# A change to a kernel

A Trainium2 kernel in raw Bass. Each change is traced through the code before it is run; then its result is given, and at the end why.

## The inputs

From the reference program:

~~~python
kernel_name = 'mk_gnn_resnorm_d1_gnn_r8_9aa351'
~~~

The reference program's inputs, by name, type and shape:

~~~text
x: float32 [4096, 512]
src: int32 [131072]
dst: int32 [131072]
edge_attr_8: float32 [131072, 8]
L0_gnn_Wq: float32 [512, 512]
L0_gnn_bq: float32 [512]
L0_gnn_Wk: float32 [512, 512]
L0_gnn_bk: float32 [512]
L0_gnn_Wv: float32 [512, 512]
L0_gnn_bv: float32 [512]
L0_gnn_Wo: float32 [512, 512]
L0_gnn_bo: float32 [512]
L0_gnn_ln1_g: float32 [512]
L0_gnn_ln1_b: float32 [512]
L0_gnn_ln2_g: float32 [512]
L0_gnn_ln2_b: float32 [512]
L0_gnn_W1: float32 [512, 1024]
L0_gnn_b1: float32 [1024]
L0_gnn_W2: float32 [1024, 512]
L0_gnn_b2: float32 [512]
~~~

## The kernel

This version passes the check below. Parts that the changes do not touch are left out, as marked.

~~~python
from contextlib import ExitStack
import concourse.bass as bass
from concourse import mybir
F32 = mybir.dt.float32
BF16 = mybir.dt.bfloat16
I32 = mybir.dt.int32
I16 = mybir.dt.int16
ALU = mybir.AluOpType
ACT = mybir.ActivationFunctionType
AX = mybir.AxisListType
P = 128
HEADS = 8
# ... lines 13 to 18 stand in the diff
PAIRS = GROUP // 2
PEEL = 5
RING = 3
FRONT = PEEL * GROUP
PAD_BIAS = -3.0e38
# ... lines 24 to 26 left out
SEED = float(0x5F3759DF - (1 << 31))
WHOLE = 12582912.0
NO_COL = 1 << 20
def layer_kernel(nc, x, src, dst, edge_bias, Wq, bq, Wk, bk, Wv, bv, Wo, bo, ln1_g, ln1_b,
                 ln2_g, ln2_b, W1, b1, W2, b2, out):
    L, C = x.shape
    E = src.shape[0]
    HID = W1.shape[1]
    D = C // HEADS
    NT = L // P
    KT = C // P
    HT = HID // P
    HI = L // LO
    COLS = E // P
    STEPS = COLS // STREAMS
    SPI = STEPS // NT
    TB = COLS // P
    RPP = L // P
    NAREA = (E // GROUP + 6 * L) // PEEL
    NBLK = NAREA * PEEL
    SH = SUB * HEADS
    FOLD = P // SH
# ... lines 49 to 55 stand in the diff
    records = nc.dram_tensor("records", [NBLK * GROUP, REC], F32, kind="Internal").ap()
    row_info = nc.dram_tensor("row_info", [L, 4], F32, kind="Internal").ap()
    row_key = nc.dram_tensor("row_key", [L], F32, kind="Internal").ap()
    rows_ranked = nc.dram_tensor("rows_ranked", [L, 4], F32, kind="Internal").ap()
    n_groups = nc.dram_tensor("n_groups", [1, NT + 1], I32, kind="Internal").ap()
    q_rows = nc.dram_tensor("q_rows", [L, C], F32, kind="Internal").ap()
    x_rows = nc.dram_tensor("x_rows", [L, 2 * C], F32, kind="Internal").ap()
    kv = nc.dram_tensor("kv", [L, 2 * C], F32, kind="Internal").ap()
    blocks = records.rearrange("(n g) r -> n (g r)", g=GROUP)
    areas = records.rearrange("(n g) r -> n (g r)", g=FRONT)
    with ExitStack() as ctx:
        def sb(name, shape, dt=F32):
            return ctx.enter_context(nc.sbuf_tensor(name, shape, dt))
        def sem(name):
            return ctx.enter_context(nc.semaphore(name))
        HALF = GROUP * 2 * C
        region_a = sb("region_a", [P, RING * HALF])
        KV = [region_a[:, r * HALF:(r + 1) * HALF].rearrange("p (s c) -> p s c", s=GROUP) for r in range(RING)]
        pos_a = [0]
        def early(words):
            v = region_a[:, pos_a[0]:pos_a[0] + words]
            pos_a[0] += words
            return v
        edge_sb = early(COLS * HEADS)
        src_f, hi_f, lo_f = (early(COLS) for _ in range(3))
# ... lines 81 to 89 stand in the diff
        used_early = pos_a[0]
        assert used_early <= RING * HALF
        region_b = sb("region_b", [P, KT * C + KT * HID + HT * C])
        Wqkv = region_b[:, 0:3 * KT * C].rearrange("p (w k n) -> p w k n", w=3, k=KT)
        keys_all = region_b[:, 3 * KT * C:3 * KT * C + L]
        Wo_sb = region_b[:, 0:KT * C].rearrange("p (k n) -> p k n", k=KT)
        W1_sb = region_b[:, KT * C:KT * C + KT * HID].rearrange("p (k n) -> p k n", k=KT)
        W2_sb = region_b[:, KT * C + KT * HID:].rearrange("p (k n) -> p k n", k=HT)
        REGION_C = 17536
        region_c = sb("region_c", [P, REGION_C])
        pos_c = [0]
        def part(words):
# ... lines 102 to 121 stand in the diff
        info_w = part(4 * LO)[0:HI, :].rearrange("h (l w) -> h l w", w=4)
        iota_f = part(P)
        key_col, rank_f = part(RPP), part(RPP)
        rank_i = part(RPP).bitcast(I32)
        info_sb = part(RPP * 4).rearrange("p (j w) -> p j w", w=4)
        rec_w = [part(STREAMS * REC).rearrange("p (s r) -> p s r", s=STREAMS) for _ in range(2)]
        rank_w, base_w = part(STREAMS), part(STREAMS)
        used_sort = pos_c[0]
        pos_c[0] = 0
        row_q = part(2 * C)
        rec_all = part(4 * FRONT * REC).rearrange("p (s r) -> p s r", r=REC)
        x_w = part(2 * C)
        acc, turned_in, turned_out = part(C), part(C), part(C)
        att, z2n = turned_in, turned_in
        attT, z2T = turned_out, turned_out
        s_w, z2, out_w = part(C), part(C), part(C)
        th, hT = part(HID // 2), part(HID)
        prods = part(GROUP * C).rearrange("p (s c) -> p s c", s=GROUP)
        vw = part(GROUP * C).rearrange("p (s c) -> p s c", s=GROUP)
        scT_sb, vT_sb = part(2 * P), part(C)
        assert max(used_sort, pos_c[0]) <= REGION_C
# ... lines 143 to 153 stand in the diff
        ng_i = sb("ng_i", [NT, 1], I32)
        ln1_cols = sb("ln1_cols", [P, 2, KT])
        ln2_cols = sb("ln2_cols", [P, 2, KT])
        b1_col = sb("b1_col", [P, HT])
        b1_half = sb("b1_half", [P, HT])
# ... lines 159 to 168 left out
        row_x = sb("row_x", [P, 1], I32)
        page = sb("page", [P, 1])
        past = sb("past", [P, 1])
        area_i = sb("area_i", [P, 1], I32)
        cols = [sb(f"cols{r}", [P, GROUP], I32) for r in range(RING)]
        out_idx = sb("out_idx", [P, 1], I32)
        sc = sb("sc", [P, GROUP + 1, HEADS])
        pr = sb("pr", [P, GROUP + 2, HEADS])
# ... lines 177 to 185 stand in the diff
        vT_ps, acc_ps = bank[1], bank[7]
# ... lines 187 to 193 stand in the diff
            phase1_pe weights2 q_loaded xb_ready xb_loaded cols_ready row_ready prods_a prods_b scT_ready
            scT_sb_ready sc_summed sc_ready p_ready v_pair0 v_pair1 v_pair2 v_pair3 summed0 summed1 summed2 summed3 landed0 landed1 landed2 landed3 vT_sb_ready acc_ready acc_taken
            att_ready att_turned
            att_sb wo_done z2_ready z2_turned z2_sb h_done0 h_done1 h_act0 h_act1 h_ready0 h_ready1 y_done y_taken out_ready out_sent consts_c
            s_ready quiet restarted pool_held dve_held sp_held""".split()
        S = {n: sem(n) for n in names}
        SRCB = [S["srcb0"], S["srcb1"]]
# ... lines 201 to 209 left out
        block = ctx.enter_context(nc.Block())
        def load_count(eng, t):
            return eng.value_load(n_groups[0:1, bass.ds(t, 1)], min_val=3, max_val=NBLK)
# ... lines 213 to 222 left out
        def _(sp):
            sp.dma_start(int_a, src.rearrange("(p c) -> p c", p=P)).then_inc(S["src_loaded"], 16)
            sp.dma_start(dst_i, dst.rearrange("(p c) -> p c", p=P)).then_inc(S["edges_loaded"], 16)
            sp.dma_start(edge_sb, edge_bias.rearrange("(p c) h -> p (c h)", p=P)).then_inc(S["edges_loaded"], 16)
            sp.wait_ge(S["pad_ready"], 3)
            flat = records.rearrange("(n p k) r -> n p (k r)", p=P, k=PADN)
            for n in range(flat.shape[0]):
                sp.dma_start(flat[n], pad_rec[:, :, :].rearrange("p k r -> p (k r)")).then_inc(S["table_cleared"], 16)
# ... lines 231 to 237 stand in the diff
                for to, (g, b) in ((ln1_cols, (ln1_g, ln1_b)), (ln2_cols, (ln2_g, ln2_b))):
                    sp.dma_start(to[:, 0, :], g.rearrange("(k p) -> p k", p=P)).then_inc(S["weights_loaded"], 16)
                    sp.dma_start(to[:, 1, :], b.rearrange("(k p) -> p k", p=P)).then_inc(S["weights_loaded"], 16)
                sp.dma_start(b1_col[:, :], b1.rearrange("(k p) -> p k", p=P)).then_inc(S["weights_loaded"], 16)
            sp.wait_ge(S["turned_sb"], 2)
            for to, of in ((srcT, qx_row), (hiT, kv_row)):
                sp.dma_start(to.rearrange("(b c) e -> c b e", c=P),
                             of.bitcast(I16)[:, 0:COLS].rearrange("p (b e) -> p b e", b=TB)).then_inc(S["turned_out"], 16)
            sp.wait_ge(S["info_ready"], 1)
            sp.dma_start(row_info.rearrange("(h l) w -> h (l w)", h=HI),
                         info_w[:, :, :].rearrange("h l w -> h (l w)")).then_inc(S["info_out"], 16)
            sp.dma_start(row_key.rearrange("(h l) -> h l", h=HI), key_w[:, :]).then_inc(S["info_out"], 16)
            sp.wait_ge(S["info_out"], 32)
            sp.dma_start(info_sb[:, :, :], row_info.rearrange("(p j) w -> p j w", p=P)).then_inc(S["keys_loaded"], 16)
            sp.dma_start(key_col[:, :], row_key.rearrange("(p j) -> p j", p=P)).then_inc(S["keys_loaded"], 16)
            sp.dma_start(keys_all, row_key.rearrange("(a n) -> a n", a=1).broadcast_to([P, L])).then_inc(S["keys_loaded"], 16)
            sp.wait_ge(S["turned_out"], 32)
            chunk = srcT.rearrange("(s c) e -> s (c e)", c=STREAMS)
            chunk_hi = hiT.rearrange("(s c) e -> s (c e)", c=STREAMS)
# ... lines 257 to 263 stand in the diff
            with tiles(sp) as it:
                sp.wait_ge(S["xb_ready"], it + 1)
                sp.dma_start(x_rows[bass.ts(it, P), :], xb_row).then_inc(S["x_out"], 16)
                for j in range(2, SPI):
                    load_chunks(it * SPI + j, j % 2)
                with sp.If(it < NT - 1):
                    nxt = nc.s_assert_within(it + 1, 1, NT - 1, skip_runtime_bounds_check_because="the If has it < NT - 1")
                    nxt = sp.snap(nxt)
                    sp.wait_ge(S["z1_ready"], it + 1)
                    sp.dma_start(x_in, x[bass.ts(nxt, P), :]).then_inc(S["x_loaded"], 16)
                    for b in range(2):
                        load_chunks(nxt * SPI + b, b)
                sp.wait_ge(S["qkv_sb"], it * 3 + 3)
                sp.sem_inc(S["sp_held"], 1)
                sp.dma_start(q_rows[bass.ts(it, P), :], qx_row[:, 0:C]).then_inc(S["qkv_out"], 16)
                sp.dma_start(kv[bass.ts(it, P), :], kv_row).then_inc(S["qkv_out"], 16)
# ... lines 280 to 321 left out
        def _(pool):
# ... lines 323 to 325 left out
            pool.iota(iota_i[:, :], pattern=[[1, P]], base=0, channel_multiplier=0).then_inc(S["consts_a"], 1)
            pool.iota(part_i[:, :], pattern=[[0, 1]], base=0, channel_multiplier=1).then_inc(S["consts_a"], 1)
            pool.iota(rid_i[:, :], pattern=[[1, LO]], base=0, channel_multiplier=LO).then_inc(S["consts_a"], 1)
            pool.memset(pad_rec[:, :, 0:HEADS], PAD_BIAS).then_inc(S["pad_ready"], 1)
            pool.memset(pad_rec[:, :, HEADS:HEADS + 1].bitcast(I32), NO_COL).then_inc(S["pad_ready"], 1)
            pool.memset(pad_rec[:, :, HEADS + 1:REC], 0.0).then_inc(S["pad_ready"], 1)
# ... lines 332 to 340 stand in the diff
                    hold(S["pos_ready"], it * SPI + j + 1)
                    hold(S["rec_ready"], it * SPI + j + 1)
                    for s in range(STREAMS):
                        pool.indirect_dma_start(records, bass.IndirectOffsetOnAxis(ap=pos_i[j % 2][:, s:s + 1], axis=0),
                                                rec_w[j % 2][:, s, :], None).then_inc(SCAT[j % 2], 16)
            pool.wait_ge(S["rank_ready"], 1)
            for j in range(RPP):
                pool.indirect_dma_start(rows_ranked, bass.IndirectOffsetOnAxis(ap=rank_i[:, j:j + 1], axis=0),
                                        info_sb[:, j, :], None).then_inc(S["ranked"], 16)
            for h in range(2):
                pool.wait_ge(SCAT[h], 16 * STREAMS * STEPS // 2)
            pool.wait_ge(S["qkv_out"], 32 * NT)
# ... lines 353 to 358 left out
            names = "groups now ring side off page_left late pages since n_resets n_late n_row n_sent count".split()
            groups, now, ring, side, off, page_left, late, pages, since, n_resets, n_late, n_row, n_sent, count = (
                pool.alloc_register(f"pool_{name}") for name in names)
            for r in (groups, ring, side, off, late, pages, since, n_resets, n_late, n_row, n_sent):
                pool.reg_mov(r, 0)
            pool.reg_mov(now, 1)
            def take_rows(to, of):
                pool.tensor_copy(to, of).then_inc(S["row_ready"], 1)
                pool.reg_add(n_row, n_row, 1)
                hold(S["row_ready"], pool.snap(n_row))
            def load_tile(u):
                pool.indirect_dma_start(rec_all[:, u * FRONT:(u + 1) * FRONT, :].rearrange("p s r -> p (s r)"), None, areas,
                                        bass.IndirectOffsetOnAxis(ap=row_w[:, 1:2].bitcast(I32), axis=0)).then_inc(S["rec_loaded"], 16)
                pool.indirect_dma_start(row_q[:, u * C:(u + 1) * C], None, q_rows,
                                        bass.IndirectOffsetOnAxis(ap=row_w[:, 0:1].bitcast(I32), axis=0)).then_inc(S["q_loaded"], 16)
            def load_x(u):
                take_rows(row_x[:, :], tile_row(u)[:, 0:1])
                pool.indirect_dma_start(x_w, None, x_rows, bass.IndirectOffsetOnAxis(ap=row_x[:, 0:1], axis=0)).then_inc(S["xb_loaded"], 16)
            def send():
                pool.indirect_dma_start(out, bass.IndirectOffsetOnAxis(ap=out_idx[:, 0:1], axis=0), out_w, None).then_inc(S["out_sent"], 16)
            def tile_row(u):
                return row_all[:, u, :].rearrange("p a w -> p (a w)").bitcast(I32)
            def late_page(t):
                take_rows(row_l[:, :].bitcast(I32), tile_row(bass.ds(t, 1)))
                with pool.If(pool.snap(pages) > 0):
                    pool.tensor_scalar(page[:, :], page[:, :], 1.0, None, ALU.add).then_inc(S["row_ready"], 1)
# ... lines 385 to 389 left out
                pool.tensor_scalar(past[:, :], row_l[:, 2:3], page[:, 0:1], float(NAREA - 1), ALU.is_le, ALU.mult).then_inc(S["row_ready"], 1)
                pool.reg_add(n_row, n_row, 1)
                hold(S["row_ready"], pool.snap(n_row))
                pool.tensor_scalar(area_i[:, :], row_l[:, 1:2].bitcast(I32), page[:, 0:1], past[:, 0:1], ALU.add, ALU.max).then_inc(S["row_ready"], 1)
# ... lines 394 to 396 left out
                def load(at):
                    pool.indirect_dma_start(rec_all[:, at * FRONT:(at + 1) * FRONT, :].rearrange("p s r -> p (s r)"), None, areas,
                                            bass.IndirectOffsetOnAxis(ap=area_i[:, 0:1], axis=0)).then_inc(S["more_loaded"], 16)
# ... lines 400 to 418 left out
            def gathers(r):
# ... lines 420 to 425 left out
                for s in range(GROUP):
                    if s and s % 2 == 0:
                        hold(V_READY[s // 2], now)
                    pool.indirect_dma_start(KV[r][:, s, :], None, kv, bass.IndirectOffsetOnAxis(ap=cols[r][:, s:s + 1], axis=0),
                                            bounds_check=L - 1, oob_is_err=False).then_inc(KVS[r][s // 2], 16)
                pool.reg_mov(ring, (r + 1) % RING)
            def between(t):
# ... lines 433 to 439 left out
                with pool.If(t < NT - 1):
# ... lines 441 to 443 left out
                    with pool.If(pool.snap(side) > 0):
# ... lines 445 to 447 left out
                    pool.reg_mov(count, load_count(pool, coming))
                pool.nop()
            take_rows(row_w[:, :].bitcast(I32), tile_row(slice(0, 1)))
            load_tile(0)
            pool.reg_mov(count, load_count(pool, 0))
            with tiles(pool) as t:
                n = pool.snap(count, min_val=3, max_val=NBLK)
                pool.reg_mov(off, pool.snap(pool.snap(side) * FRONT))
# ... lines 456 to 474 left out
                pool.reg_mov(side, pool.snap(pool.snap(side) * -1 + 1))
# ... lines 476 to 478 left out
            load_x(slice(NT - 1, NT))
# ... lines 480 to 484 left out
        def _(act):
            for i, to in enumerate((qx_row, kv_row)):
                for b0 in range(0, TB, 4):
                    w = min(4, TB - b0) * P
                    act.wait_ge(S["turned"], i * ((TB + 3) // 4) + b0 // 4 + 1)
                    last = act.copy(to.bitcast(I16)[:, b0 * P:b0 * P + w], bank[2 * i + b0 // 4][:, 0:w])
                last.then_inc(S["turned_sb"], 1)
            act.wait_ge(S["consts_c"], 2)
            act.wait_ge(S["edges_loaded"], 32)
            act.wait_ge(S["weights_loaded"], 16 * 13)
            act.wait_ge(S["info_ready"], 1)
            with tiles(act) as it:
                def table(j):
                    st = it * SPI + j
                    act.wait_ge(S["counted1"], st + 1)
                    act.wait_ge(S["g_done"], st)
                    act.copy(table_sb, count_ps).then_inc(S["table_ready"], 1)
                def fill(j):
                    st = it * SPI + j
                    act.wait_ge(SCAT[j % 2], (it * (SPI // 2) + j // 2) * 16 * STREAMS)
                    act.copy(rec_w[j % 2][:, :, 0:HEADS],
                             edge_sb[:, bass.ds(st * (STREAMS * HEADS), STREAMS * HEADS)].rearrange("p (s h) -> p s h", s=STREAMS)
                             )
                    act.copy(rec_w[j % 2][:, :, HEADS:HEADS + 1].rearrange("p s o -> p (s o)").bitcast(I32),
                             dst_i[:, bass.ds(st * STREAMS, STREAMS)]).then_inc(S["rec_ready"], 1)
                act.wait_ge(S["stats1"], it + 1)
                act.activation(std[:, :], mv[:, 1:2], ACT.Sqrt, bias=eps_t[:, :]).then_inc(S["std1"], 1)
                table(0)
                fill(0)
                act.wait_ge(S["z1_turned"], it + 1)
                for c in range(KT):
                    last = act.activation(zT1[:, c * P:(c + 1) * P], turn_ps[:, c * P:(c + 1) * P], ACT.Identity,
                                          bias=ln1_cols[:, 1, c:c + 1], scale=ln1_cols[:, 0, c:c + 1])
                last.then_inc(S["z1_sb"], 1)
                for j in range(1, SPI):
                    table(j)
                    fill(j)
                act.wait_ge(S["qkv_out"], it * 32)
                for w, to in enumerate((qx_row[:, 0:C], kv_row[:, 0:C], kv_row[:, C:2 * C])):
                    act.wait_ge(S["qkv_done"], it * 3 + w + 1)
                    act.activation(to, qkv_ps[w][:, :], ACT.Copy, scale=SCALE if w == 0 else 1.0).then_inc(S["qkv_sb"], 1)
            act.drain()
            act.mul(b1_half[:, :], b1_col[:, :], 0.5).then_inc(S["phase1_act"], 1)
            act.drain()
            act.preload_act_table(ACT.Exp)
            act.wait_ge(S["ng_out"], 16)
            groups, now, at, count, older = (act.alloc_register(f"act_{n}") for n in ("groups", "now", "at", "count", "older"))
            act.reg_mov(older, 0)
            act.reg_mov(groups, 0)
# ... lines 534 to 550 left out
            def weigh():
                v_part = region_a[:, bass.ds(act.snap(at, min_val=0, max_val=(RING - 1) * HALF), HALF)].rearrange("p (s c) -> p s c", s=GROUP)
                for s in range(SUB):
                    if s % 2 == 0:
                        act.wait_ge(SUMMED[s // 2], now)
                    for hd in range(HEADS):
                        of = slice(hd * D, (hd + 1) * D)
                        last = act.activation(vw[:, s, of], v_part[:, s, C + hd * D:C + (hd + 1) * D], ACT.Copy, scale=pr[:, s + 1, hd:hd + 1])
# ... lines 559 to 563 left out
            def turn_z2(k):
                act.wait_ge(S["z2_turned"], k + 1)
                for c in range(KT):
                    last = act.activation(z2T[:, c * P:(c + 1) * P], turn_ps[:, c * P:(c + 1) * P], ACT.Identity,
                                          bias=ln2_cols[:, 1, c:c + 1], scale=ln2_cols[:, 0, c:c + 1])
                last.then_inc(S["z2_sb"], 1)
            def hidden(k, a):
# ... lines 571 to 575 left out
                for c in range(HT // 2):
                    ps = h_ps[a][:, c * P:(c + 1) * P]
                    half_b = b1_half[:, a * HT // 2 + c:a * HT // 2 + c + 1]
                    act.activation(th[:, c * P:(c + 1) * P], ps, ACT.Tanh, bias=half_b, scale=0.5)
                    last = act.activation(hT[:, a * HID // 2 + c * P:a * HID // 2 + (c + 1) * P], ps, ACT.Identity, bias=half_b, scale=0.5)
# ... lines 581 to 607 left out
            with tiles(act) as t:
                act.reg_mov(count, load_count(act, t))
                body(t, None)
                with act.Fori(1, act.snap(count, min_val=3, max_val=NBLK)) as i:
# ... lines 612 to 621 left out
        def _(dve):
            def hold(semaphore, value):
                dve.wait_ge(semaphore, value)
                dve.sem_inc(S["dve_held"], 1)
            dve.wait_ge(S["consts_a"], 3)
            dve.tensor_copy(iota_f[:, :], iota_i[:, :])
# ... lines 628 to 641 stand in the diff
            dve.tensor_scalar(triT[:, :], iota_f[:, :], part_f[:, 0:1], None, ALU.is_gt)
            dve.wait_ge(S["src_loaded"], 16)
            dve.tensor_copy(src_f, int_a)
            dve.tensor_scalar(int_b, int_a, LO.bit_length() - 1, None, ALU.arith_shift_right)
            dve.drain()
            dve.tensor_copy(hi_f, int_b)
            dve.drain()
            dve.tensor_scalar(int_b, int_a, LO - 1, None, ALU.bitwise_and)
# ... lines 650 to 652 left out
            dve.drain().then_inc(S["keys_ready"], 1)
            def one_hots(b, c0):
                dve.tensor_tensor(hi_oh[b][:, :, :], hi_f[:, bass.ds(c0, STREAMS)].unsqueeze(2).broadcast_to([P, STREAMS, HI]),
                                  iota_f[:, 0:HI].unsqueeze(1).broadcast_to([P, STREAMS, HI]), ALU.is_equal)
                return dve.tensor_tensor(lo_oh[b][:, :, :], lo_f[:, bass.ds(c0, STREAMS)].unsqueeze(2).broadcast_to([P, STREAMS, LO]),
                                         iota_f[:, 0:LO].unsqueeze(1).broadcast_to([P, STREAMS, LO]), ALU.is_equal)
            with dve.Fori(0, STEPS // 2) as i:
                for b in range(2):
# ... lines 661 to 667 stand in the diff
            dve.tensor_scalar(deg_i[:, :], deg[:, :], float(GROUP - 1), None, ALU.add)
            dve.drain()
            dve.tensor_scalar(nb_i[:, :], deg_i[:, :], GROUP.bit_length() - 1, None, ALU.arith_shift_right)
            dve.drain()
            dve.tensor_scalar(width[:, :], nb_i[:, :], 1.0 / PEEL, (3.0 - PEEL) / PEEL, ALU.mult, ALU.add)
            dve.drain()
            dve.tensor_scalar(width[:, :], width[:, :], WHOLE, WHOLE, ALU.add, ALU.subtract)
            dve.drain()
            dve.tensor_scalar(width[:, :], width[:, :], 1.0, None, ALU.add)
            dve.drain()
            dve.tensor_tensor_scan(cum[:, :], ones_lo[:, :], width[:, :], 0.0, ALU.mult, ALU.add)
            dve.drain()
            dve.tensor_copy(offs[:, :], cum[:, LO - 1:LO]).then_inc(S["prefix_in"], 1)
            dve.tensor_tensor(blk[:, :], cum[:, :], width[:, :], ALU.subtract)
            dve.drain()
            dve.wait_ge(S["prefix_out"], 1)
            dve.tensor_scalar(blk[:, :], blk[:, :], turn_ps[0:HI, 0:1], None, ALU.add)
            dve.drain()
            dve.tensor_scalar(start_tab[:, 0, :], blk[:, :], float(FRONT), None, ALU.mult)
            dve.drain()
            for s in range(1, STREAMS):
                dve.tensor_tensor(start_tab[:, s, :], start_tab[:, s - 1, :], hist[:, s - 1, :], ALU.add)
                dve.drain()
            dve.tensor_copy(info_w[:, :, 0].bitcast(I32), rid_i[:, :])
            dve.tensor_copy(info_w[:, :, 1].bitcast(I32), blk[:, :])
            dve.tensor_copy(info_w[:, :, 2], width[:, :])
            dve.tensor_copy(info_w[:, :, 3], nb_i[:, :])
            dve.tensor_scalar(key_w[:, :], nb_i[:, :], 2047.0, float(L), ALU.min, ALU.mult)
            dve.drain()
            dve.tensor_tensor(key_w[:, :], key_w[:, :], rid_f[:, :], ALU.subtract)
            dve.drain().then_inc(S["info_ready"], 1)
# ... lines 699 to 706 stand in the diff
                    st = it * SPI + j
# ... lines 708 to 726 stand in the diff
                    dve.wait_ge(SCAT[b], (it * (SPI // 2) + j // 2) * 16 * STREAMS)
                    dve.tensor_tensor(pos_i[b][:, :], base_w[:, :], rank_w[:, :], ALU.add).then_inc(S["pos_ready"], 1)
                dve.wait_ge(S["x_loaded"], it * 16 + 16)
                dve.bn_stats(stats[:, :], x_in)
                dve.drain()
                dve.bn_aggr(mv[:, 0:2], stats[:, :]).then_inc(S["stats1"], 1)
                dve.wait_ge(S["x_out"], it * 16)
                dve.tensor_tensor(xb_row[:, 0:C], x_in, bo_all, ALU.add)
                dve.tensor_tensor(xb_row[:, C:2 * C], x_in, b2_all, ALU.add).then_inc(S["xb_ready"], 1)
                step(0)
                dve.wait_ge(S["std1"], it + 1)
                dve.reciprocal(rstd[:, 0:1], std[:, :])
                dve.drain()
                dve.wait_ge(S["z1_turned"], it)
                dve.tensor_scalar(z1, x_in, mv[:, 0:1], rstd[:, 0:1], ALU.subtract, ALU.mult).then_inc(S["z1_ready"], 1)
                step(1)
                dve.tensor_scalar(greater, keys_all, key_col[:, bass.ds(it, 1)], 0.0, ALU.is_gt, ALU.add,
                                  accum_out=rank_f[:, bass.ds(it, 1)])
                for j in range(2, SPI):
# ... lines 746 to 754 left out
            dve.wait_ge(S["qkv_out"], 32 * NT)
            groups, now, at, was, off, front, page_left, late, count, q_at, older, oldest, sent = (dve.alloc_register(f"dve_{n}") for n in (
                "groups", "now", "at", "was", "off", "front", "page_left", "late", "count", "q_at", "older", "oldest", "sent"))
# ... lines 758 to 764 left out
            def slots(reg):
                return region_a[:, bass.ds(dve.snap(reg, min_val=0, max_val=(RING - 1) * HALF), HALF)].rearrange("p (s c) -> p s c", s=GROUP)
            def heads(ap):
                return ap.rearrange("p (h d) -> p h d", h=HEADS)
            def products():
                q = row_q[:, bass.ds(dve.snap(q_at, min_val=0, max_val=C), C)]
                kv_in = slots(at)
                dve.wait_ge(S["scT_ready"], groups)
                for pair in range(PAIRS):
                    of = slice(2 * pair, 2 * pair + 2)
                    dve.wait_ge(LANDED[pair], now)
                    last = dve.tensor_tensor(prods[:, of, :], kv_in[:, of, 0:C],
                                             q.unsqueeze(1).broadcast_to([P, 2, C]), ALU.mult)
                    if pair % 2:
                        last.then_inc(PRODS[pair // 2], 1)
            def weigh():
                kv_in = slots(was)
                dve.wait_ge(S["p_ready"], groups)
                for s in range(SUB, GROUP, 2):
                    dve.wait_ge(SUMMED[s // 2], groups)
                    dve.tensor_tensor(vw[:, s:s + 2, :].rearrange("p s (h d) -> p s h d", h=HEADS),
                                      kv_in[:, s:s + 2, C:2 * C].rearrange("p s (h d) -> p s h d", h=HEADS),
                                      pr[:, s + 1:s + 3, :].unsqueeze(3).broadcast_to([P, 2, HEADS, D]),
                                      ALU.mult).then_inc(V_READY[s // 2], 1)
            def add_sum():
                dve.wait_ge(S["acc_ready"], groups)
                dve.tensor_tensor(acc, acc, acc_ps[:, :], ALU.add).then_inc(S["acc_taken"], 1)
                dve.drain()
            def scale(of):
                return dve.tensor_tensor(heads(acc), heads(of), pr[:, 0, :].unsqueeze(2).broadcast_to([P, HEADS, D]), ALU.mult)
            def add_weights():
                dve.tensor_tensor(pr[:, GROUP + 1, :], l_run[:, :], pr[:, 0, :], ALU.mult)
# ... lines 797 to 800 left out
            def finish(k):
# ... lines 802 to 807 left out
                dve.tensor_tensor(heads(att), heads(acc), l_inv[:, :].unsqueeze(2).broadcast_to([P, HEADS, D]), ALU.mult).then_inc(S["att_ready"], 1)
            def softmax(bias):
# ... lines 810 to 814 left out
                dve.tensor_tensor(sc[:, :, :], sc[:, :, :], m_run[:, :].unsqueeze(1).broadcast_to([P, GROUP + 1, HEADS]),
                                  ALU.subtract).then_inc(S["sc_ready"], 1)
                dve.drain()
            def silu(k, a):
                of = slice(a * HID // 2, (a + 1) * HID // 2)
                dve.wait_ge(H_ACT[a], k)
                dve.scalar_tensor_tensor(hT[:, of], th, 1.0, hT[:, of], ALU.add, ALU.mult).then_inc(H_READY[a], 1)
            def last_stats(k):
                dve.wait_ge(S["y_done"], k + 1)
                dve.tensor_tensor(s_w, s_w, y_ps[:, :], ALU.add).then_inc(S["y_taken"], 1)
# ... lines 825 to 841 left out
            def middle(k):
# ... lines 843 to 851 left out
                dve.tensor_scalar(z2n, z2, mv[:, 0:1], rstd[:, 0:1], ALU.subtract, ALU.mult).then_inc(S["z2_ready"], 1)
# ... lines 853 to 857 left out
            def residual():
                dve.tensor_tensor(s_w, z2, x_w[:, C:2 * C], ALU.add).then_inc(S["s_ready"], 1)
# ... lines 860 to 871 left out
            def body(t, stage):
# ... lines 873 to 894 left out
                if stage == 2:
                    dve.wait_ge(S["acc_ready"], groups)
                    scale(acc_ps[:, :]).then_inc(S["acc_taken"], 1)
# ... lines 898 to 901 left out
                if stage == 3:
                    add_sum()
                    scale(acc)
                    add_weights()
                    dve.drain()
                if stage < 3:
                    page_in = rec_all[:, bass.ds(dve.snap(front, min_val=0, max_val=FRONT), FRONT), 0:HEADS]
                    softmax(page_in[:, stage * GROUP:(stage + 1) * GROUP, :])
                else:
                    softmax(rec_all[:, bass.ds(dve.snap(off, min_val=0, max_val=4 * FRONT - GROUP), GROUP), 0:HEADS])
# ... lines 912 to 927 left out
            with tiles(dve) as t:
                dve.reg_mov(count, load_count(dve, t))
# ... lines 930 to 934 left out
                further(dve, dve.snap(count, min_val=3, max_val=NBLK), lambda i: body(t, 3))
# ... lines 936 to 939 left out
            scale(acc)
# ... lines 941 to 944 left out
            last_norm(slice(NT - 3, NT - 2))
# ... lines 946 to 953 left out
            last_norm(slice(NT - 2, NT - 1))
# ... lines 955 to 959 left out
            last_norm(slice(NT - 1, NT))
        @block.tensor
        def _(pe):
            pe.wait_ge(S["keys_ready"], 1)
            for i, of in enumerate((src_f, hi_f)):
                for b in range(TB):
                    last = pe.transpose(bank[2 * i + b // 4][:, (b % 4) * P:(b % 4 + 1) * P], of[:, b * P:(b + 1) * P], ident[:, :])
# ... lines 967 to 992 stand in the diff
                    st = it * SPI + j
                    b = j % 2
# ... lines 995 to 1009 stand in the diff
                    last.then_inc(S["qkv_done"], 1)
                step(0)
                pe.wait_ge(S["z1_ready"], it + 1)
                for c in range(KT):
                    last = pe.transpose(turn_ps[:, c * P:(c + 1) * P], z1[:, c * P:(c + 1) * P], ident[:, :])
                last.then_inc(S["z1_turned"], 1)
                for j in range(1, SPI):
                    step(j)
                    if j == 1:
                        pe.wait_ge(S["z1_sb"], it + 1)
                    project(j - 1)
                for w in range(SPI - 1, 3):
                    project(w)
            pe.wait_ge(S["qkv_done"], 3 * NT)
            pe.sem_inc(S["phase1_pe"], 1)
            pe.wait_ge(S["qkv_sb"], 3 * NT)
            pe.wait_ge(S["sel_free"], STEPS + 1)
            pe.wait_ge(S["ng_out"], 16)
            groups, now, ahead, count, older = (pe.alloc_register(f"pe_{n}") for n in ("groups", "now", "ahead", "count", "older"))
# ... lines 1029 to 1035 left out
            def sum_d(a):
# ... lines 1037 to 1040 left out
                for i in range(D // FOLD):
                    last = pe.matmul(scT_ps[:, a * P:(a + 1) * P], prod_cols[:, i, a * SH:(a + 1) * SH], ident[:, :],
# ... lines 1043 to 1050 left out
            def sum_v(pair):
# ... lines 1052 to 1054 left out
                for s in (2 * pair, 2 * pair + 1):
                    for c in range(KT):
                        last = pe.matmul(vT_ps[:, c * P:(c + 1) * P], vw[:, s, c * P:(c + 1) * P], ident[:, :],
                                         start=s == 0 and c == 0, stop=s == GROUP - 1, is_transpose=True,
                                         skip_group_check=True)
                last.then_inc(SUMMED[pair], 1)
            def turn_sum():
                pe.wait_ge(S["vT_sb_ready"], now)
                pe.wait_ge(S["acc_taken"], groups)
                for c in range(KT):
                    last = pe.transpose(acc_ps[:, c * P:(c + 1) * P], vT_sb[:, c * P:(c + 1) * P], ident[:, :])
                last.then_inc(S["acc_ready"], 1)
            def turn_att(k):
                pe.wait_ge(S["att_ready"], k)
                for c in range(KT):
                    last = pe.transpose(turn_ps[:, c * P:(c + 1) * P], att[:, c * P:(c + 1) * P], ident[:, :])
# ... lines 1071 to 1181 left out
~~~

## The check

Each version is built for the chip and then run in the instruction-level simulator with its race detector on. The run must end, and the outputs must be finite and agree with the reference within bounds. A version can fail by a data race, a semaphore race, a deadlock, NaN or inf, wrong values, a read of memory that it has not written, or a refusal by the build. The simulator fills memory that was never written with NaN and refuses most reads of bytes that still belong to an earlier tile.

## Change 1, to the kernel above

~~~diff
--- before.py
+++ after.py
@@ -13,6 +13,7 @@
 GROUP = 8
 SUB = GROUP // 2
 STREAMS = 8
+SIDE = STREAMS // 2
 REC = 12
 LO = 64
 EPS = 1e-5
@@ -49,7 +50,7 @@
     PADN = 80
     SCALE = float(D) ** -0.5
     assert HT == 8 and FOLD == 4 and D % FOLD == 0 and NT > 1
-    assert L < 1 << 15
+    assert L < 1 << 15 and 2 * HI == P
     assert SPI % 2 == 0 and SPI * NT == STEPS and (NBLK * GROUP) % (P * PADN) == 0 and NT % 2 == 0
     srcT = nc.dram_tensor("srcT", [COLS, P], I16, kind="Internal").ap()
     hiT = nc.dram_tensor("hiT", [COLS, P], I16, kind="Internal").ap()
@@ -81,9 +82,7 @@
         int_a, int_b, dst_i = (early(COLS).bitcast(I32) for _ in range(3))
         x_in = early(C)
         srcb = [early(STREAMS * P // 2).bitcast(I16) for _ in range(2)]
-        hib_at = pos_a[0]
-        hib = [early(STREAMS * P // 2).bitcast(I16)[0:HI, :] for _ in range(2)]
-        hib_rest = region_a[HI:P, hib_at:pos_a[0]]
+        hib = [early(SIDE * P // 2).bitcast(I16) for _ in range(2)]
         qx_row, kv_row = early(2 * C), early(2 * C)
         z1, zT1 = early(C), early(C)
         ranked_sb = early(P * 4)[0:NT, :].rearrange("t (p w) -> t p w", w=4)
@@ -102,20 +101,22 @@
             v = region_c[:, pos_c[0]:pos_c[0] + words]
             pos_c[0] += words
             return v
-        hitT = [part(STREAMS * P)[0:HI, :] for _ in range(2)]
+        hitT = [part(SIDE * P) for _ in range(2)]
         sel = part(STREAMS * LO)
         eq = part(STREAMS * P // 2).bitcast(BF16)
-        table_sb = part(STREAMS * LO)[0:HI, :]
+        table_sb = part(SIDE * LO)
         greater = part(L // 2).bitcast(BF16)
         pad_rec = part(PADN * REC).rearrange("p (k r) -> p k r", k=PADN)
         hist = part(STREAMS * LO)[0:HI, :].rearrange("h (s l) -> h s l", s=STREAMS)
         start_tab = part(STREAMS * LO)[0:HI, :].rearrange("h (s l) -> h s l", s=STREAMS)
-        bias3 = part(3 * C)[0:1, :]
+        bias3, bias_top, bias_rest = (part(3 * C)[0:3, :] for _ in range(3))
+        bias_bf = part(3 * C // 2).bitcast(BF16)[0:3, :]
+        ones_bf = part(P // 2).bitcast(BF16)[0:3, :]
         bo_all, b2_all, xb_row = part(C), part(C), part(2 * C)
         hi_oh = [part(STREAMS * HI // 2).bitcast(BF16).rearrange("p (s l) -> p s l", s=STREAMS) for _ in range(2)]
         lo_oh = [part(STREAMS * LO // 2).bitcast(BF16).rearrange("p (s l) -> p s l", s=STREAMS) for _ in range(2)]
         zeros_bf = part(STREAMS * LO // 2).bitcast(BF16)
-        tri, triT = part(P), part(P)
+        tri, triT, shifted = part(P), part(P), part(P)
         iota_i = part(P).bitcast(I32)
         deg, width, cum, blk, ones_lo, rid_f, key_w = (part(LO)[0:HI, :] for _ in range(7))
         deg_i, nb_i, rid_i = (part(LO)[0:HI, :].bitcast(I32) for _ in range(3))
@@ -143,11 +144,13 @@
         pos_i = [sb(f"pos_i{i}", [P, STREAMS], I32) for i in range(2)]
         part_i = sb("part_i", [P, 1], I32)
         part_f = sb("part_f", [P, 1])
+        side_i = sb("side_i", [P, 1], I32)
+        side_f = sb("side_f", [P, 1])
+        first_f = sb("first_f", [P, 3])
         ident = sb("ident", [P, P])
         fold = sb("fold", [P, SH])
         quarter_f = sb("quarter_f", [P, 1])
         quarter_i = sb("quarter_i", [P, 1], I32)
-        ones = sb("ones", [1, P])
         eps_t = sb("eps_t", [P, 1])
         offs = sb("offs", [HI, 1])
         ng_f = sb("ng_f", [NT, 1])
@@ -177,9 +180,11 @@
         m_run = sb("m_run", [P, HEADS])
         l_run = sb("l_run", [P, HEADS])
         l_inv = sb("l_inv", [P, HEADS])
-        bank = [ctx.enter_context(nc.psum_tensor(f"bank{i}", [P, 512], F32)) for i in range(8)]
-        count_ps = bank[0][0:HI, :]
-        sel_ps = [bank[1], bank[6]]
+        bank = [ctx.enter_context(nc.psum_tensor(f"bank{i}", [P, 512], F32)) for i in range(6)]
+        wide_ps = ctx.enter_context(nc.psum_tensor("wide", [P, 2, 512], F32))
+        bank += [wide_ps[:, 0, :], wide_ps[:, 1, :]]
+        hist_ps = bank[0][0:HI, :]
+        count_ps = bank[0][:, 0:SIDE * LO]
         turn_ps = bank[2]
         qkv_ps = bank[3:6]
         scT_ps, sc_ps = bank[0][:, 0:2 * P], bank[0][:, 2 * P:2 * P + 2 * SH]
@@ -187,7 +192,7 @@
         wo_ps, y_ps = bank[3], bank[4]
         h_ps = bank[5:7]
         names = """kv00 kv01 kv02 kv03 kv10 kv11 kv12 kv13 kv20 kv21 kv22 kv23 more_loaded rec_loaded src_loaded edges_loaded weights_loaded consts_a pad_ready
-            table_cleared keys_ready turned turned_sb turned_out onehots_free onehots_ready hist_done prefix_in
+            table_cleared bias_cut keys_ready turned turned_sb turned_out onehots_free onehots_ready hist_done prefix_in
             prefix_out info_ready info_out keys_loaded srcb0 srcb1 srcb_used hit_ready g_done sel_free oh1_ready
             counted1 table_ready pos_ready rec_ready scat0 scat1 x_loaded stats1 std1 z1_ready z1_turned z1_sb x_out
             qkv_done qkv_sb qkv_out rank_ready ranked ranked_loaded ng_ready ng_out phase1_dve phase1_act
@@ -231,7 +236,7 @@
             for w, W in enumerate((Wq, Wk, Wv)):
                 sp.dma_start(Wqkv[:, w], W.rearrange("(k p) n -> p k n", p=P)).then_inc(S["weights_loaded"], 16)
             for w, b in enumerate((bq, bk, bv)):
-                sp.dma_start(bias3[:, w * C:(w + 1) * C], b.rearrange("(a n) -> a n", a=1)).then_inc(S["weights_loaded"], 16)
+                sp.dma_start(bias3[:, w * C:(w + 1) * C], b.rearrange("(a n) -> a n", a=1).broadcast_to([3, C])).then_inc(S["weights_loaded"], 16)
             for to, b in ((bo_all, bo), (b2_all, b2)):
                 sp.dma_start(to, b.rearrange("(a n) -> a n", a=1).broadcast_to([P, C])).then_inc(S["weights_loaded"], 16)
             with nc.allow_non_contiguous_dma(reason="vectors of a few KB to columns"):
@@ -257,7 +262,9 @@
             def load_chunks(st, b):
                 sp.wait_ge(S["srcb_used"], st + 1)
                 sp.dma_start(srcb[b], chunk[bass.ds(st, 1), :].broadcast_to([P, STREAMS * P])).then_inc(SRCB[b], 16)
-                sp.dma_start(hib[b], chunk_hi[bass.ds(st, 1), :].broadcast_to([HI, STREAMS * P])).then_inc(SRCB[b], 16)
+                for side in range(2):
+                    of = slice(side * SIDE * P, (side + 1) * SIDE * P)
+                    sp.dma_start(hib[b][side * HI:(side + 1) * HI, :], chunk_hi[bass.ds(st, 1), of].broadcast_to([HI, SIDE * P])).then_inc(SRCB[b], 16)
             sp.dma_start(x_in, x[0:P, :]).then_inc(S["x_loaded"], 16)
             for b in range(2):
                 load_chunks(b, b)
@@ -332,9 +339,30 @@
             pool.memset(rec_w[0][:, :, HEADS + 1:REC], 0.0).then_inc(S["consts_c"], 1)
             pool.memset(rec_w[1][:, :, HEADS + 1:REC], 0.0).then_inc(S["consts_c"], 1)
             pool.memset(region_a[:, used_early:], 0.0).then_inc(S["consts_c"], 1)
-            pool.wait_ge(S["consts_c"], 3)
-            pool.memset(hib_rest, 0.0).then_inc(S["consts_c"], 1)
-            pool.wait_ge(S["consts_c"], 4)
+            pool.memset(ones_bf, 1.0).then_inc(S["consts_c"], 1)
+            pool.wait_ge(S["consts_a"], 3)
+            for k in range(3):
+                pool.tensor_scalar(first_f[:, k:k + 1], part_i[:, :], float(k), None, ALU.is_equal).then_inc(S["consts_c"], 1)
+            pool.wait_ge(S["consts_c"], 7)
+            pool.wait_ge(S["weights_loaded"], 16 * 13)
+            pool.tensor_copy(bias_bf, bias3).then_inc(S["bias_cut"], 1)
+            pool.wait_ge(S["bias_cut"], 1)
+            pool.tensor_copy(bias_top, bias_bf).then_inc(S["bias_cut"], 1)
+            pool.wait_ge(S["bias_cut"], 2)
+            pool.tensor_tensor(bias_rest, bias3, bias_top, ALU.subtract).then_inc(S["bias_cut"], 1)
+            pool.wait_ge(S["bias_cut"], 3)
+            pool.tensor_copy(bias_bf, bias_rest).then_inc(S["bias_cut"], 1)
+            pool.wait_ge(S["bias_cut"], 4)
+            pool.tensor_copy(bias3, bias_bf).then_inc(S["bias_cut"], 1)
+            pool.wait_ge(S["bias_cut"], 5)
+            pool.tensor_tensor(bias_rest, bias_rest, bias3, ALU.subtract).then_inc(S["bias_cut"], 1)
+            pool.wait_ge(S["bias_cut"], 6)
+            for k, piece in enumerate((bias_top, bias3, bias_rest)):
+                pool.tensor_scalar(piece, piece, first_f[0:3, k:k + 1], None, ALU.mult).then_inc(S["bias_cut"], 1)
+            pool.wait_ge(S["bias_cut"], 9)
+            pool.tensor_tensor(bias_top, bias_top, bias3, ALU.add).then_inc(S["bias_cut"], 1)
+            pool.wait_ge(S["bias_cut"], 10)
+            pool.tensor_tensor(bias_bf, bias_top, bias_rest, ALU.add).then_inc(S["bias_cut"], 1)
             pool.wait_ge(S["table_cleared"], 16 * (NBLK * GROUP // (P * PADN)))
             with tiles(pool) as it:
                 for j in range(SPI):
@@ -628,14 +656,16 @@
             dve.tensor_copy(part_f[:, :], part_i[:, :])
             dve.tensor_copy(rid_f[:, :], rid_i[:, :])
             dve.memset(zeros_bf[:, :], 0.0)
-            dve.memset(ones[:, :], 1.0)
             dve.memset(ones_lo[:, :], 1.0)
             dve.memset(eps_t[:, :], EPS)
             dve.drain()
             dve.tensor_scalar(quarter_i[:, :], part_i[:, :], FOLD.bit_length() - 1, None, ALU.arith_shift_right)
             dve.drain()
             dve.tensor_copy(quarter_f[:, :], quarter_i[:, :])
-            dve.drain()
+            dve.tensor_scalar(side_i[:, :], part_i[:, :], HI - 1, None, ALU.bitwise_and)
+            dve.drain()
+            dve.tensor_copy(side_f[:, :], side_i[:, :])
+            dve.tensor_scalar(shifted[:, :], iota_f[:, :], -float(HI), part_f[:, 0:1], ALU.add, ALU.is_equal)
             dve.tensor_scalar(fold[:, :], iota_f[:, 0:SH], quarter_f[:, 0:1], None, ALU.is_equal)
             dve.tensor_scalar(ident[:, :], iota_f[:, :], part_f[:, 0:1], None, ALU.is_equal)
             dve.tensor_scalar(tri[:, :], iota_f[:, :], part_f[:, 0:1], None, ALU.is_lt)
@@ -661,7 +691,7 @@
                     dve.wait_ge(S["onehots_free"], i * 2 + b + 1)
                     one_hots(b, (i * 2 + b) * STREAMS).then_inc(S["onehots_ready"], 1)
             dve.wait_ge(S["hist_done"], 1)
-            dve.tensor_copy(hist[:, :, :].rearrange("h s l -> h (s l)"), count_ps)
+            dve.tensor_copy(hist[:, :, :].rearrange("h s l -> h (s l)"), hist_ps)
             dve.drain()
             dve.tensor_reduce(deg[:, :], hist[:, :, :].rearrange("h s l -> h l s"), AX.X, ALU.add)
             dve.drain()
@@ -699,8 +729,8 @@
             dve.wait_ge(S["keys_loaded"], 48)
             dve.wait_ge(S["weights_loaded"], 16 * 13)
             def hits(b, n):
-                dve.wait_ge(SRCB[b], n * 32)
-                dve.tensor_scalar(hitT[b], hib[b], part_f[0:HI, 0:1], None, ALU.is_equal).then_inc(S["hit_ready"], 1)
+                dve.wait_ge(SRCB[b], n * 48)
+                dve.tensor_scalar(hitT[b], hib[b], side_f[:, 0:1], None, ALU.is_equal).then_inc(S["hit_ready"], 1)
             hits(0, 1)
             with tiles(dve) as it:
                 def step(j):
@@ -708,19 +738,20 @@
                     b = j % 2
                     dve.wait_ge(S["counted1"], st)
                     one_hots(b, st * STREAMS).then_inc(S["oh1_ready"], 1)
-                    if j < SPI - 1:
-                        hits(1 - b, it * (SPI // 2) + (j + 1) // 2 + 1)
-                    else:
-                        with dve.If(it < NT - 1):
-                            hits(0, (it + 1) * (SPI // 2) + 1)
                     dve.drain()
                     for s in range(STREAMS):
                         last = dve.scalar_tensor_tensor(eq[:, s * P:(s + 1) * P], srcb[b][:, s * P:(s + 1) * P],
                                                         src_f[:, bass.ds(st * STREAMS + s, 1)], tri[:, :],
                                                         ALU.is_equal, ALU.mult, accum_out=rank_w[:, s:s + 1])
                     last.then_inc(S["srcb_used"], 1)
+                    if j < SPI - 1:
+                        hits(1 - b, it * (SPI // 2) + (j + 1) // 2 + 1)
+                    else:
+                        with dve.If(it < NT - 1):
+                            hits(0, (it + 1) * (SPI // 2) + 1)
                     dve.wait_ge(S["g_done"], st + 1)
-                    dve.tensor_tensor(sel, sel_ps[b][:, :], lo_oh[b][:, :, :].rearrange("p s l -> p (s l)"), ALU.mult).then_inc(S["sel_free"], 1)
+                    dve.tensor_tensor(sel.rearrange("p (a n) -> p a n", a=2), wide_ps[:, :, b * SIDE * LO:(b + 1) * SIDE * LO],
+                                      lo_oh[b][:, :, :].rearrange("p (a s) l -> p a (s l)", a=2), ALU.mult).then_inc(S["sel_free"], 1)
                     dve.drain()
                     dve.tensor_reduce(base_w[:, :], sel.rearrange("p (s l) -> p s l", s=STREAMS), AX.X, ALU.add)
                     dve.drain()
@@ -967,26 +998,35 @@
                     if b % 4 == 3 or b == TB - 1:
                         last.then_inc(S["turned"], 1)
             pe.wait_ge(S["turned_sb"], 2)
-            pe.matmul(count_ps, zeros_bf[:, 0:HI], zeros_bf[:, :], start=True, stop=True)
+            pe.matmul(hist_ps, zeros_bf[:, 0:HI], zeros_bf[:, :], start=True, stop=True)
             pe.sem_inc(S["onehots_free"], 2)
             pe.sem_inc(S["srcb_used"], 2)
+            def tally(b):
+                for s in range(STREAMS):
+                    last = pe.matmul(hist_ps[:, s * LO:(s + 1) * LO], hi_oh[b][:, s, :], lo_oh[b][:, s, :],
+                                     start=False, stop=True, skip_group_check=True)
+                return last
             def count(b):
-                for s in range(STREAMS):
-                    last = pe.matmul(count_ps[:, s * LO:(s + 1) * LO], hi_oh[b][:, s, :], lo_oh[b][:, s, :],
-                                     start=False, stop=True, skip_group_check=True)
+                for s in range(SIDE):
+                    for side in range(2):
+                        last = pe.matmul(count_ps[side * HI:(side + 1) * HI, s * LO:(s + 1) * LO], hi_oh[b][:, side * SIDE + s, :],
+                                         lo_oh[b][:, side * SIDE + s, :], start=False, stop=True, skip_group_check=True)
                 return last
             with pe.Fori(0, STEPS // 2) as i:
                 for b in range(2):
                     pe.wait_ge(S["onehots_ready"], i * 2 + b + 1)
-                    count(b).then_inc(S["onehots_free"], 1)
+                    tally(b).then_inc(S["onehots_free"], 1)
             pe.wait_ge(S["onehots_free"], STEPS + 2)
             pe.sem_inc(S["hist_done"], 1)
             pe.wait_ge(S["prefix_in"], 1)
             pe.matmul(turn_ps[0:HI, 0:1], triT[0:HI, 0:HI], offs[:, :], start=True, stop=True).then_inc(S["prefix_out"], 1)
             pe.wait_ge(S["info_ready"], 1)
-            pe.matmul(count_ps, ident[0:HI, 0:HI], start_tab[:, :, :].rearrange("h s l -> h (s l)"),
-                      start=True, stop=True).then_inc(S["counted1"], 1)
+            for side, of in enumerate((ident, shifted)):
+                last = pe.matmul(count_ps, of[0:HI, :], start_tab[:, side * SIDE:(side + 1) * SIDE, :].rearrange("h s l -> h (s l)"),
+                                 start=side == 0, stop=side == 1)
+            last.then_inc(S["counted1"], 1)
             pe.wait_ge(S["weights_loaded"], 16 * 13)
+            pe.wait_ge(S["bias_cut"], 11)
             pe.sem_inc(S["sel_free"], 1)
             with tiles(pe) as it:
                 def step(j):
@@ -995,15 +1035,17 @@
                     pe.wait_ge(S["hit_ready"], st + 1)
                     pe.wait_ge(S["table_ready"], st + 1)
                     pe.wait_ge(S["sel_free"], st)
-                    for s in range(STREAMS):
-                        last = pe.matmul(sel_ps[b][:, s * LO:(s + 1) * LO], hitT[b][:, s * P:(s + 1) * P],
-                                         table_sb[:, s * LO:(s + 1) * LO], start=True, stop=True)
+                    for s in range(SIDE):
+                        for side in range(2):
+                            rows = slice(side * HI, (side + 1) * HI)
+                            last = pe.matmul(wide_ps[:, side, (b * SIDE + s) * LO:(b * SIDE + s + 1) * LO], hitT[b][rows, s * P:(s + 1) * P],
+                                             table_sb[rows, s * LO:(s + 1) * LO], start=True, stop=True)
                     last.then_inc(S["g_done"], 1)
                     pe.wait_ge(S["oh1_ready"], st + 1)
                     count(b).then_inc(S["counted1"], 1)
                 def project(w):
                     pe.wait_ge(S["qkv_sb"], it * 3)
-                    pe.matmul(qkv_ps[w][:, :], ones[:, :], bias3[:, w * C:(w + 1) * C], start=True, stop=False)
+                    pe.matmul(qkv_ps[w][:, :], ones_bf, bias_bf[:, w * C:(w + 1) * C], start=True, stop=False)
                     for c in range(KT):
                         last = pe.matmul(qkv_ps[w][:, :], zT1[:, c * P:(c + 1) * P], Wqkv[:, w, c, :],
                                          start=False, stop=c == KT - 1)
~~~

### Trace

1. Hunks in order.
 - `SIDE = 4`, and an assert that `2 * HI == P`.
 - `hib` becomes two int16 buffers on all 128 partitions; `hib_rest` goes.
 - `hitT` and `table_sb` are halved in width and use 128 partitions. Three 3-row bias buffers, `bias_bf`, `ones_bf` and `shifted` are added.
 - `side_i`, `side_f`, `first_f` are added; `ones` goes.
 - PSUM: banks 6 and 7 become `wide_ps`, `count_ps` is `[128, 256]` of bank 0, `hist_ps` is new, `sel_ps` (banks 1 and 6) goes.
 - Semaphore `bias_cut` is added.
 - SP: bias rows are broadcast to 3, and `hib` takes two DMAs.
 - Pool: the bias is cut into bf16 pieces.
 - DVE: new constants, the histogram source, 48 per chunk, `hits` moved behind `eq`, and `sel` reads `wide_ps`.
 - PE: `tally`, split `count`, two table matmuls, split select, bf16 bias matmul.

2. Sizes. The phase 2 sum is 27C + 3712 words, which equals 17536 at C = 512. The assert gives HI = 64, so L = 4096, NT = 32, RPP = 32.
The sort part is:
 - `hitT` 1024, `sel` 512, `eq` 512, `table_sb` 256, `greater` 2048, `pad_rec` 960, `hist` and `start_tab` 1024: 6336.
 - Biases 4608, `bias_bf` and `ones_bf` 832, `bo_all` to `xb_row` 2048: 13824.
 - One-hots 1024, `zeros_bf` 256, three triangles 384, `iota_i` 128, ten HI tiles 640: 16256.
 - `info_w` 256, `iota_f` 128, key, rank and info 224, `rec_w` 192, `rank_w` and `base_w` 16: 17072.
This is at most 17536, so the assert holds. `region_a` keeps its size.

3. Do the chunk counts agree? Each `load_chunks` adds 16 for `srcb` and 2 × 16 for `hib`, which is 48, and `hits` waits for `n * 48`. First chunk: 48 for `hits(0, 1)`. The next load on that b waits for `srcb_used >= 3`, which is the 2 seeded plus the `eq` of step 0. The `hits` that read this buffer was issued before that `eq` with a drain between. No early refill can fill the count.

4. Can moving `hits` behind `eq` deadlock? Step j's `hits(1 - b)` needs chunk st+1, whose load waits for `srcb_used >= st + 2`, met by the seed and the `eq` of steps 0 to st-1. At the last j of a tile the load also needs `z1_ready`, incremented before `step(1)`. PE's `hit_ready >= st + 1` is met in step st-1. No cycle. Its write of `hitT[1 - b]` follows DVE's `g_done >= st` wait of the previous step, so PE has finished reading that buffer.

5. Start table. `shifted` is 1 where column = partition + 64. With `ident[0:64, :]` as stationary operand the 128 output rows take streams 0..3 in rows 0..63 and zero below. The `shifted` matmul, `start=False`, adds streams 4..7 in rows 64..127 and zeros above. The first one covers four quadrants and columns 0..255, so the bits are set for the second and for every later `count`. `hist_ps` was copied before `info_ready`, which PE waits for.

6. `count`. For side 1 the output starts at partition 64 with M = 64, a legal column tile. The sides share bank 0 but lie in different quadrants, which the Trainium skill's PSUM page allows at one time. `count(b)` follows the `table_ready` wait, so ACT's read is over. The stream index `side * SIDE + s` matches the table halves.

7. Bias pieces. `consts_c` collects 3 old memsets, `ones_bf` and 3 `first_f`: 7, as waited. `bias_cut` runs 1..6, three scalings to 9, then 10 and 11; PE waits for 11. `weights_loaded` is 3 + 3 + 2 + 4 + 1 = 13 DMAs. Row k of `bias_bf` ends as piece k alone, and a K = 3 product with ones adds them into fp32 PSUM. The residue is far below fp32 noise that matters. All operands are SBUF at partition 0, legal for Pool, and every dependent Pool instruction has a semaphore wait. This closes.

8. `side_f` is partition & 63: `side_i` is written, drained, then copied, and later drains precede `hits`. `hib` rows 64..127 are written by the second DMA, so the removed memset leaves nothing unread there. The other leftovers of `region_a` do not depend on it: `used_early` still starts the memset.

9. Select within one step. Side 0 uses `hitT[0:64]` and `table_sb[0:64]`, row tile 0, into bank 6. Side 1 uses rows 64..127, row tile 64, into bank 7. The two row tiles never meet in one bank, so the row-tile rule holds. Each matmul has K = 64, `start=True` and nothing to accumulate, so clearing bank bits is harmless.

10. Select across steps. Columns are `b * 256` to `b * 256 + 255` of both banks. Step 0 (b = 0) writes columns 0..255 of banks 6 and 7, and step 1 (b = 1) columns 256..511 of the same two banks. Before, b chose bank 1 or bank 6. Is PE's step 1 ordered behind DVE's read for step 0?
 - `pe.wait_ge(S["sel_free"], st)`: PE itself seeds 1, so for st = 1 the wait passes with no DVE read done. For st = 9 it needs 8 reads, steps 0..7, while the read of step 8 is open. At the last step, STEPS-1, the read of STEPS-2 is open.
 - `hit_ready >= st + 1`: that `hits` stands in front of the `sel` read in DVE's step st-1, so it orders nothing after it.
 - `table_ready >= st + 1`: ACT waits for `counted1` (PE's own count) and `g_done`, neither of which comes from the `sel` read.
 - `oh1_ready` is waited for after the select matmuls, so it comes too late.
No chain from DVE's `sel` read to PE's next select exists. The step is printed in full, from `st =` to `counted1`.

11. Do the disjoint columns save it? As bytes, yes: 0..255 against 256..511. As banks, no. The Trainium skill's PSUM page says a TensorE write and a VectorE read in one bank and quadrant collide even at disjoint columns, and asks for semaphores by bank and quadrant. All four quadrants are touched by both sides.
Timing: after `g_done`, DVE starts a 512-element read with a PSUM input, which takes about (120 + 512) / 0.96, some 660 ns. PE needs 8 short counts and then the transposes (after `step(0)`) or `project(j - 1)` (after a later `step(j)`), and ACT a 256-column copy, before the next select. A DVE that arrives late from its eight `eq` instructions and `hits` can make the read meet the writes.

12. The `sel` operands: output `[P, 2, 256]`, input `wide_ps[:, :, ...]` the same shape, `lo_oh` viewed as `p a (s l)`. One PSUM input only. The stream order is a * 4 + s on both sides, so the values would be right. Phase 2 uses `bank[6]` and `bank[7]` only after `sel_free >= STEPS + 1`.

13. Forecast. Counts, space, values and waits close everywhere except step 10. There the double buffer moved from two banks to two halves of the same banks while `sel_free` kept its slack of one step. That leaves a PE write and a DVE read of one bank unordered, a PSUM bank conflict. What remains open is whether the overlap is reported when only columns differ.

Verdict before the run: it fails with a data race (chance of passing: 36 in 100).

### Result

The version failed with a data race.

~~~text
PsumBankConflict: PSUM bank conflict (core 0): PE WRITE(wide) and the earlier DVE READ(wide) both use PSUM bank 6, partitions 0-31, and nothing orders them: the earlier instruction is DVE instruction #334 and engine PE is only synchronized with DVE instructions through #333.
Prior Instruction I-2199 : DVE TensorTensor wait:S[g_done]>=R[DVE_tmp_2196] out=[dt.float32@region_c_set+1024:[[17536, 128], [1, 512]]] in=[dt.float32@wide_set+256:[[1024, 128], [512, 2], [1, 256]], dt.bfloat16@region_c_set+29184:[[35072, 128], [1, 512]]] op=AluOpType.mult  update:S[sel_free]++1
Current Instruction I-3311 :  PE Matmult wait:S[sel_free]>=R[PE_tmp_3275] out=[dt.float32@wide_set:[[1024, 128], [1, 64]]] in=[dt.float32@region_c_set+2048:[[17536, 64], [1, 64]], dt.float32@region_c_set:[[17536, 64], [1, 128]]] start_tensor_calc=True stop_tensor_calc=True tile_size=(64, 128) tile_position=(0, 0) 
~~~

## Trying a fix

Step 10 found it: PE I-3311 writes bank 6 with DVE I-2199, instruction #334, still open; PE is synchronized only through #333. `sel_free >= st` with PE's seed of 1 proves the reads of steps 0 to st-2. Both halves now share banks 6 and 7, so the wait must also cover step st-1: `st + 1`.

~~~diff
--- before.py
+++ after.py
@@ -1035,5 +1035,5 @@
                     pe.wait_ge(S["hit_ready"], st + 1)
                     pe.wait_ge(S["table_ready"], st + 1)
-                    pe.wait_ge(S["sel_free"], st)
+                    pe.wait_ge(S["sel_free"], st + 1)
                     for s in range(SIDE):
                         for side in range(2):
~~~

The seed plus the reads of steps 0 to st-1 give exactly st + 1, so no earlier read is open at the select. The read of step st-1 needs `g_done >= st`, already given by PE's previous step, and its `hits` need no later PE work, so no cycle appears. The next increment follows `g_done` of step st, after the wait. The final `STEPS + 1` still fits. A second fault in the untested bias or phase 2 code remains the main risk. Chance of passing: 85 in 100.

The patched version passed the check.

The pass confirms that counting the read of step st-1 closes the conflict without a deadlock, on the simulator, since the patched version was not run on a chip. The fault is cured and the change kept whole. What goes is the overlap of that read with the next select at j = 2 and later; earlier positions were ordered already.

## Why change 1 failed

The deciding rule is from the Trainium skill's PSUM page: software orders two engines by bank and quadrant, because disjoint columns of one bank still collide.

The kernel before the change had the same slack in `sel_free`, but `sel_ps = [bank[1], bank[6]]` put adjacent steps in different banks.

On a chip. The page measured `PSUM_COLLISION` and wrong reads where two such accesses overlap. How often this kernel would overlap is not run.

The trace in hindsight. The forecast was right. Step 10 decided it and step 11 supplied the bank rule.

Step 10 overreaches: "No chain from DVE's `sel` read to PE's next select exists". Before `step(1)` PE waits for `z1_ready`, which DVE raises after the read in `step(0)`, so st = 1 is ordered. ACT's `table(0)` also follows `stats1`, raised after the previous tile's last read. Step 10 lists only `counted1` and `g_done` for ACT and misses this wait, so j = 0 is ordered too.

Its example of st = 9 is false as well. SPI is even, and `project(j - 1)` has only three matrices, so SPI is at most 4. SPI = 2 would leave only the two ordered positions and no conflict to report, so SPI is 4. Then st = 9 is j = 1, and `z1_ready` orders it behind the read of step 8. Its other example, STEPS-1, is j = 3 and is open. The open positions are j = 2 and 3, and the reported b = 1 read before a b = 0 write fits j = 2.

Step 12 on phase 2's use of banks 6 and 7 rests partly on left-out lines. The result settles step 13's doubt: different columns are still reported.

To carry over. When a PSUM double buffer is re-laid, recount which reads the reuse semaphore covers. Where the two halves share a bank and a quadrant, the waits must also order a write of one half by one engine behind another engine's open read of the other half, since disjoint columns do not separate them; different banks or different quadrants do. Test each loop position for other waits before naming the step that races.
